# Layer-normed butterfly feed-forward, causal sixteen-head attention, then the feed-forward again

A Trainium2 kernel in Tile, and a series of changes to it. Each change is traced through the code, then its result is given.

The kernel builds dense up and down weights from butterfly factors, then handles the sequence in chunks of 512 rows. Each `part_a` lane normalises, runs `ffn` and stores q and k splits and v to DRAM tiles; each `part_c` lane projects the attention output and runs `ffn` again. `s_stream` finds row maxima of the scores and `st_stream` computes transposed scores, their exponentials and the product with v, sharing six `kring` key tiles. The Python functions `drive`, `s_to` and `put` interleave these generators by a modelled clock `now`, which fixes the order in which the code is issued. Tile then orders the engines by data and by slots, with four "x" banks, three "s" banks and one accumulator bank in PSUM.

## The inputs

The reference program's inputs, by name, type and shape:

~~~text
L0_attn_x: float32 [1, 4096, 256]
L0_attn_WQ: float32 [16, 16, 256]
L0_attn_WK: float32 [16, 16, 256]
L0_attn_WV: float32 [16, 16, 256]
L0_attn_WO: float32 [16, 256, 16]
L0_ffn_W_exp: float32 [256, 1024]
L0_ffn_b_exp: float32 [1024]
L0_ffn_up_weights: float32 [10, 512, 2, 2]
L0_ffn_up_bias: float32 [1024]
L0_ffn_down_weights: float32 [10, 512, 2, 2]
L0_ffn_W_con: float32 [1024, 256]
L0_ffn_b_con: float32 [256]
L0_ffn_down_bias: float32 [256]
~~~

## The kernel

This version passes the check below.

~~~python
from contextlib import ExitStack
import numpy as np
import concourse.bass as bass
import concourse.tile as tile
from concourse import mybir
from concourse._compat import with_exitstack
F32 = mybir.dt.float32
F32R = mybir.dt.float32r
BF16 = mybir.dt.bfloat16
AF = mybir.ActivationFunctionType
ALU = mybir.AluOpType
AX = mybir.AxisListType
P = 128
D = 256
HID = 1024
NH = 16
CH = 512
NST = 10
NEG = -1.0e30
LEAD = 24
PMD = 2.0
SRATE = 0.6
NPRE = 3
PND = 2.5
LFRAC = 0.6
NK = 6
NXT = 5
LASTF = 0.0
AVH = 3
NS = 3
@with_exitstack
def kernel_body(
    ctx: ExitStack,
    tc: tile.TileContext,
    x: bass.AP,
    wexp: bass.AP,
    wcon: bass.AP,
    bfly: bass.AP,
    upb: bass.AP,
    brow: bass.AP,
    wproj: bass.AP,
    cmat: bass.AP,
    cmask: bass.AP,
    out: bass.AP,
):
    nc = tc.nc
    NCH = x.shape[0] // CH
    cpool = ctx.enter_context(tc.tile_pool(name="cpool", bufs=1))
    dpool = ctx.enter_context(tc.tile_pool(name="dpool", bufs=1, space=bass.MemoryType.DRAM))
    ps = ctx.enter_context(tc.tile_pool(name="ps", bufs=1, space=bass.MemoryType.PSUM))
    psav = ctx.enter_context(tc.tile_pool(name="psav", bufs=1, space=bass.MemoryType.PSUM))
    def bank(name, tag="x", dt=F32):
        return ps.tile([P, CH], dt, tag=tag, name=name, bufs={"x": 7 - NS, "s": NS}[tag])
    tables = {"cur": None, "last": {}, "n": 0}
    def after(ins, others, reason):
        for o in others:
            tc.add_manual_dep(
                ins.ins, o.ins.name, mybir.DependencyInfo(mybir.DependencyClass.NoSync, mybir.DependencyReason.DATA), reason=reason
            )
    def act(ins, table=None):
        if table is None:
            return ins
        if tables["cur"] != table:
            tables["prev"] = tables["last"].get(tables["cur"], [])[-24:]
            tables["last"][table] = []
            tables["cur"] = table
        after(ins, tables["prev"], "table")
        tables["last"][table].append(ins)
        return ins
    ident = cpool.tile([P, P], F32, tag="ident", name="ident")
    identb = cpool.tile([P, P], BF16, tag="identb", name="identb")
    mask = cpool.tile([P, CH], F32, tag="mask", name="mask")
    hb = cpool.tile([P, D], F32, tag="hb", name="hb")
    mhalf = cpool.tile([P, 4], F32, tag="mhalf", name="mhalf")
    ones = cpool.tile([3, 4, CH], BF16, tag="ones", name="ones")
    beff = cpool.tile([P, 8], F32, tag="beff", name="beff")
    wup_h = cpool.tile([P, 2, HID], F32R, tag="wup_h", name="wup_h")
    wup_l = cpool.tile([P, 2, HID], F32R, tag="wup_l", name="wup_l")
    wdn_h = cpool.tile([P, 8, D], F32R, tag="wdn_h", name="wdn_h")
    wdn_l = cpool.tile([P, 8, D], F32R, tag="wdn_l", name="wdn_l")
    wp_h = cpool.tile([P, 4, 2, D], F32R, tag="wp_h", name="wp_h")
    wp_l = cpool.tile([P, 4, 2, D], F32R, tag="wp_l", name="wp_l")
    avb = [psav.tile([P, CH], F32, tag=f"av{i}", name=f"av{i}") for i in range(1)]
    kd = [[dpool.tile([96, 8, CH], BF16, tag=f"kd{c}_{h}", name=f"kd{c}_{h}") for h in range(2)] for c in range(NCH)]
    qd = [[dpool.tile([96, 8, CH], BF16, tag=f"qd{c}_{h}", name=f"qd{c}_{h}") for h in range(2)] for c in range(NCH)]
    vd = [dpool.tile([P, 4, 4, 4, 17], F32, tag=f"vd{c}", name=f"vd{c}") for c in range(NCH)]
    w0 = ctx.enter_context(tc.tile_pool(name="w0", bufs=1))
    def xhatT(src, name):
        st = w0.tile([P, 4, 6], F32, tag="st", name=f"st{name}", bufs=2)
        mv = w0.tile([P, 4, 2], F32, tag="mv", name=f"mv{name}", bufs=2)
        ve = w0.tile([P, 4], F32, tag="ve", name=f"ve{name}", bufs=2)
        rs = w0.tile([P, 4], F32, tag="rs", name=f"rs{name}", bufs=2)
        for t in range(4):
            nc.vector.bn_stats(st[:, t, :], src[:, t, :])
            nc.vector.bn_aggr(mv[:, t, :], st[:, t, :])
        nc.gpsimd.tensor_scalar(ve, mv[:, :, 1], 1e-5, None, op0=ALU.add)
        nc.gpsimd.tensor_tensor(rs, ve, mhalf, ALU.pow)
        yield 0.0, 3.4
        yield "want"
        xh = w0.tile([P, 4, D], F32, tag="xh", name=f"xh{name}", bufs=1)
        for t in range(4):
            nc.vector.tensor_scalar(
                xh[:, t, :], src[:, t, :], mv[:, t, 0:1], rs[:, t : t + 1], op0=ALU.subtract, op1=ALU.mult
            )
        yield 0.0, 1.6
        return (yield from transpose_split(xh, name))
    def transpose_split(src, name):
        th = w0.tile([P, 2, CH], F32R, tag="th", name=f"th{name}", bufs=2)
        tl = w0.tile([P, 2, CH], F32R, tag="tl", name=f"tl{name}", bufs=2)
        for kc in range(2):
            pp = bank(f"ptr{name}{kc}")
            for t in range(4):
                nc.tensor.transpose(pp[:, t * P : (t + 1) * P], src[:, t, kc * P : (kc + 1) * P], ident)
            act(nc.scalar.activation(th[:, kc, :], pp, AF.Identity))
            nc.vector.tensor_tensor(tl[:, kc, :], pp, th[:, kc, :].bitcast(F32), ALU.subtract)
            yield 0.45, 0.0
        yield 0.0, 1.5
        return th, tl
    def prod3(dst, lhs, rhs):
        n = 0
        for kc in range(2):
            for a, b in ((0, 0), (0, 1), (1, 0)):
                nc.tensor.matmul(dst, lhs[a](kc), rhs[b](kc), start=(n == 0), stop=(n == 5))
                n += 1
    def ffn(th, tl, dst, name):
        yb = [bank(f"yb{name}{i}") for i in range(2)]
        def down(m, gh, gl):
            for t in range(4):
                o = yb[t // 2][:, (t % 2) * D : (t % 2 + 1) * D]
                tk = slice(t * P, (t + 1) * P)
                for i, (g, w) in enumerate(((gh, wdn_h), (gh, wdn_l), (gl, wdn_h))):
                    nc.tensor.matmul(
                        o,
                        g[:, tk],
                        w[:, m, :],
                        start=(m == 0 and t % 2 == 0 and i == 0),
                        stop=(m == 7 and t % 2 == 1 and i == 2),
                        skip_group_check=True,
                    )
        pend = []
        for m in range(8):
            pu = bank(f"pu{name}{m}", "x")
            ms = slice(m * P, (m + 1) * P)
            prod3(
                pu,
                [lambda k: wup_h[:, k, ms], lambda k: wup_l[:, k, ms]],
                [lambda k: th[:, k, :], lambda k: tl[:, k, :]],
            )
            g32 = w0.tile([P, CH], F32, tag="g32", name=f"g32{name}{m}", bufs=2)
            gh = w0.tile([P, CH], F32R, tag="gh", name=f"gh{name}{m}", bufs=3)
            gl = w0.tile([P, CH], F32R, tag="gl", name=f"gl{name}{m}", bufs=3)
            act(nc.scalar.activation(gh, pu, AF.Gelu, bias=beff[:, m : m + 1]), "gelu")
            act(nc.scalar.activation(g32, pu, AF.Gelu, bias=beff[:, m : m + 1]), "gelu")
            nc.gpsimd.tensor_tensor(gl, g32, gh.bitcast(F32), ALU.subtract)
            pend.append((m, gh, gl))
            if m == 7:
                slots[0] -= 1
            if m == 4:
                nc.gpsimd.tensor_tensor(dst, dst, hb.unsqueeze(1).broadcast_to([P, 4, D]), ALU.add)
            yield 1.3, 0.0
            if len(pend) == 3:
                down(*pend.pop(0))
                yield 1.3, 0.0
        for p in pend:
            down(*p)
            yield 1.3, 0.0
        for i in range(2):
            dv = dst[:, 2 * i : 2 * i + 2, :]
            nc.vector.tensor_tensor(dv, yb[i].rearrange("p (t d) -> p t d", t=2), dv, ALU.add)
        yield "done"
        yield 0.0, 1.0
    x1s = {}
    slots = [0]
    def part_a(c):
        n = f"a{c}"
        xt = w0.tile([P, 4, D], F32, tag="x", name=f"x{n}", bufs=NXT)
        nc.sync.dma_start(xt, x[c * CH : (c + 1) * CH, :].rearrange("(t p) d -> p t d", p=P))
        yield 0.0, 0.0
        th, tl = yield from xhatT(xt, n)
        yield "head"
        x1 = x1s[c] = xt
        yield from ffn(th, tl, x1, n)
        th, tl = yield from xhatT(x1, n + "b")
        xs = [lambda k: th[:, k, :], lambda k: tl[:, k, :]]
        for j in range(2):
            for half in range(2):
                pq = bank(f"pq{n}{j}{half}")
                hs = slice(half * P, (half + 1) * P)
                prod3(pq, [lambda k: wp_h[:, j, k, hs], lambda k: wp_l[:, j, k, hs]], xs)
                pt = w1.tile([P, 3, CH], BF16, tag="pt", name=f"pt{n}{j}{half}", bufs=2)
                r1 = w1.tile([P, CH], F32, tag="r1", name=f"r1{n}{j}{half}", bufs=2)
                act(nc.scalar.activation(pt[:, 0, :], pq, AF.Identity))
                nc.vector.tensor_tensor(r1, pq, pt[:, 0, :], ALU.subtract)
                act(nc.scalar.activation(pt[:, 1, :], r1, AF.Identity))
                nc.gpsimd.tensor_tensor(pt[:, 2, :], r1, pt[:, 1, :], ALU.subtract)
                d = (qd, kd)[j][c][half]
                dv = d[0:96].rearrange("(r k) h q -> (k h) r q", k=16)
                if j == 1:
                    nc.sync.dma_start(dv[:, 0:3, :], pt)
                    nc.sync.dma_start(dv[:, 3:5, :], pt[:, 0:2, :])
                    nc.sync.dma_start(dv[:, 5, :], pt[:, 0, :])
                else:
                    nc.sync.dma_start(dv[:, 0:3, :], pt[:, 0:1, :].broadcast_to([P, 3, CH]))
                    nc.sync.dma_start(dv[:, 3:5, :], pt[:, 1:2, :].broadcast_to([P, 2, CH]))
                    nc.sync.dma_start(dv[:, 5, :], pt[:, 2, :])
                yield 1.3, 0.3
        vs = w1.tile([P, 4, 4, 4, 17], F32, tag="vs", name=f"vs{n}", bufs=1)
        nc.gpsimd.memset(vs[:, :, :, :, 16], 1.0)
        for i in range(2):
            pv = bank(f"pv{n}{i}")
            for tt in range(2):
                t = 2 * i + tt
                tk = slice(t * P, (t + 1) * P)
                o = pv[:, tt * D : (tt + 1) * D]
                k = 0
                for kc in range(2):
                    for a, b in ((th, wp_h), (th, wp_l), (tl, wp_h)):
                        nc.tensor.matmul(
                            o, a[:, kc, tk], b[:, 2, kc, :], start=(tt == 0 and k == 0), stop=(tt == 1 and k == 5), skip_group_check=True
                        )
                        k += 1
                act(
                    nc.scalar.activation(
                        vs[:, :, t, :, 0:16], o.rearrange("p (g h v) -> p g h v", g=4, h=4), AF.Identity
                    )
                )
            yield 1.4, 0.3
        nc.sync.dma_start(vd[c], vs)
        slots[0] -= 1
        yield 0.0, 0.0
    attns = {}
    def part_c(c):
        n = f"c{c}"
        yield "want"
        th, tl = yield from transpose_split(attns.pop(c), n)
        x1 = x1s.pop(c)
        x2 = x1
        for i in range(2):
            po = bank(f"po{n}{i}")
            for tt in range(2):
                t = 2 * i + tt
                tk = slice(t * P, (t + 1) * P)
                o = po[:, tt * D : (tt + 1) * D]
                k = 0
                for kc in range(2):
                    for a, b in ((th, wp_h), (th, wp_l), (tl, wp_h)):
                        nc.tensor.matmul(
                            o, a[:, kc, tk], b[:, 3, kc, :], start=(tt == 0 and k == 0), stop=(tt == 1 and k == 5), skip_group_check=True
                        )
                        k += 1
            nc.vector.tensor_tensor(
                x2[:, 2 * i : 2 * i + 2, :], po.rearrange("p (t d) -> p t d", t=2), x1[:, 2 * i : 2 * i + 2, :], ALU.add
            )
            yield 1.4, 0.3
        slots[0] -= 1
        th, tl = yield from xhatT(x2, n + "b")
        yield "head"
        yield from ffn(th, tl, x2, n)
        nc.sync.dma_start(out[c * CH : (c + 1) * CH, :].rearrange("(t p) d -> p t d", p=P), x2)
        yield 0.0, 0.0
    kring = []
    kpos = [0]
    qtiles = {}
    def load_k(c, g, kc, which):
        kt = kring[kpos[0] % NK]
        kpos[0] += 1
        h0 = (g % 2) * 4
        nc.sync.dma_start(kt[0:96], kd[kc][g // 2][:, h0 : h0 + 4, :])
        return kt
    def s_stream(c, g):
        qt = w1.tile([99, 4, CH], BF16, tag="qt", name=f"qt{c}_{g}", bufs=3)
        h0 = (g % 2) * 4
        nc.sync.dma_start(qt[0:96], qd[c][g // 2][:, h0 : h0 + 4, :])
        qtiles[c, g] = qt
        mx = w1.tile([P, 4, 4, NCH], F32, tag="mx", name=f"mx{c}_{g}", bufs=2)
        for kc in range(c + 1):
            kt = load_k(c, g, kc, "s")
            for t in range(4):
                for h in range(4):
                    sp = bank(f"s{c}_{g}_{kc}_{t}_{h}", "s")
                    w = CH if kc < c else (t + 1) * P
                    nc.tensor.matmul(sp[:, :w], qt[0:96, h, t * P : (t + 1) * P], kt[0:96, h, :w], start=True, stop=True)
                    if kc < c:
                        nc.vector.tensor_reduce(out=mx[:, t, h, kc : kc + 1], in_=sp, axis=AX.X, op=ALU.max)
                    else:
                        jk = w1.tile([P, CH], BF16, tag="jk", name="jk", bufs=3)
                        nc.vector.tensor_tensor_reduce(
                            out=jk[:, :w],
                            in0=sp[:, :w],
                            in1=mask[:, CH - w : CH],
                            scale=1.0,
                            scalar=NEG,
                            op0=ALU.add,
                            op1=ALU.max,
                            accum_out=mx[:, t, h, kc : kc + 1],
                        )
                    yield
        nm = w1.tile([P, 4, 4], F32, tag="nm", name=f"nm{c}_{g}", bufs=2)
        r1 = w1.tile([P, 4, 4], F32, tag="nr1", name=f"nr1{c}_{g}", bufs=2)
        mp = w1.tile([P, 4, 3, 4], BF16, tag="mp", name=f"mp{c}_{g}", bufs=2)
        if c == 0:
            nc.gpsimd.tensor_scalar(nm, mx[:, :, :, 0], -1.0, None, op0=ALU.mult)
        else:
            nc.vector.tensor_reduce(out=nm, in_=mx[:, :, :, : c + 1], axis=AX.X, op=ALU.max, negate=True)
        nc.gpsimd.tensor_copy(mp[:, :, 0, :], nm)
        nc.gpsimd.tensor_tensor(r1, nm, mp[:, :, 0, :], ALU.subtract)
        nc.gpsimd.tensor_copy(mp[:, :, 1, :], r1)
        nc.gpsimd.tensor_tensor(mp[:, :, 2, :], r1, mp[:, :, 1, :], ALU.subtract)
        def rows():
            pm = bank(f"pm{c}_{g}", "x", BF16)
            for t in range(4):
                nc.tensor.transpose(pm[:12, t * P : (t + 1) * P], mp[:, t].rearrange("p r h -> p (r h)"), identb)
            mt = w1.tile([12, CH], BF16, tag="mt", name=f"mt{c}_{g}", bufs=2)
            act(nc.scalar.activation(mt, pm[:12, :], AF.Identity))
            for r in range(3):
                nc.sync.dma_start(qt[96 + r : 97 + r, :, :], mt[4 * r : 4 * r + 4, :])
        defer(PMD, ("pm", c, g), rows)
        yield
    def st_stream(c, g):
        qt = qtiles.pop((c, g))
        av = avb[(4 * c + g) % len(avb)]
        nkb = 4 * (c + 1)
        kt = vt = None
        def avmm(kb, ptiles, vt):
            off = max(0, kb - 4 * c) * P
            for h in range(4):
                nc.tensor.matmul(
                    av[32 * h : 32 * h + 17, off:],
                    vt[:, kb % 4, h, :],
                    ptiles[h][:, : CH - off],
                    start=(kb == 0),
                    stop=(kb == nkb - 1),
                    tile_position=(0, 32 * h),
                    skip_group_check=True,
                )
        pend = None
        for kb in range(nkb):
            kc = kb // 4
            if kb % 4 == 0:
                kt = load_k(c, g, kc, "t")
                vt = w1.tile([P, 4, 4, 17], F32, tag="vt", name=f"vt{c}_{g}_{kc}", bufs=3)
                nc.sync.dma_start(vt, vd[kc][:, g])
            off = max(0, kb - 4 * c) * P
            w = CH - off
            pts = []
            for h in range(4):
                sp = bank(f"st{c}_{g}_{kb}_{h}", "x")
                nc.tensor.matmul(
                    sp[:, :w], kt[:, h, (kb % 4) * P : (kb % 4 + 1) * P], qt[:, h, off:], start=True, stop=True
                )
                pt = w1.tile([P, CH], F32, tag="p", name=f"p{c}_{g}_{kb}_{h}", bufs=8)
                act(nc.scalar.activation(pt[:, :w], sp[:, :w], AF.Exp, scale=0.25), "exp")
                if kb >= 4 * c:
                    nc.gpsimd.affine_select(pt[:, :P], pt[:, :P], [[1, P]], ALU.is_ge, 0.0, base=0, channel_multiplier=-1)
                pts.append(pt)
                if h == AVH and pend is not None:
                    yield 0.43
                    avmm(*pend)
                    yield 0.91
                elif h != 0 and h != 2:
                    yield 0.43
            pend = (kb, pts, vt)
        avmm(*pend)
        yield 0.91
        ev = w1.tile([P, CH], F32, tag="ev", name=f"ev{c}_{g}", bufs=2)
        act(nc.scalar.activation(ev, av, AF.Identity))
        def normalize():
            if g == 0:
                attns[c] = w1.tile([P, 4, D], F32, tag="attn", name=f"attn{c}", bufs=2)
            pn = bank(f"pn{c}_{g}")
            for t in range(4):
                nc.tensor.transpose(pn[:, t * P : (t + 1) * P], ev[:, t * P : (t + 1) * P], ident)
            pv = pn.rearrange("p (t h v) -> p t h v", t=4, h=4)
            rc = w1.tile([P, 4, 4], F32, tag="rc", name=f"rc{c}_{g}", bufs=2)
            nc.vector.reciprocal(rc, pv[:, :, :, 16])
            nc.vector.tensor_tensor(
                attns[c][:, :, g * 64 : (g + 1) * 64].rearrange("p t (h v) -> p t h v", h=4),
                pv[:, :, :, 0:16],
                rc.unsqueeze(3).broadcast_to([P, 4, 4, 16]),
                ALU.mult,
            )
        defer(PND, ("pn", c, g), normalize)
        yield 0.0
    now = [0.0]
    deferred = []
    def defer(delay, key, fn):
        deferred.append((now[0] + delay, key, fn))
    def flush(match=None):
        for d in list(deferred):
            if d[0] <= now[0] or (match is not None and match(d[1])):
                deferred.remove(d)
                d[2]()
    phases = [[(c, g) for g in range(4) for c in range(min(2, NCH))]]
    phases += [[(c, g) for g in range(4)] for c in range(2, NCH)]
    groups = [x for p in phases for x in p]
    s_units = [16 * (c + 1) + 1 for c, _ in groups]
    pend = []
    def s_all():
        for c, g in groups:
            drive(pend, lambda: fa[c].state == "end")
            yield from s_stream(c, g)
    s_iter = s_all()
    s_done = 0
    def s_to(pos):
        nonlocal s_done
        while s_done < pos:
            if next(s_iter, "end") == "end":
                s_done = 1 << 30
            else:
                s_done += 1
    class Lane:
        def __init__(self, gen, left, start=None):
            self.gen, self.start = gen, start
            self.left = left
            self.ready, self.state = 0.0, "new"
            self.want, self.wanted = False, 0
        def step(self):
            if self.state == "new":
                self.state = "head"
                if self.start:
                    self.start()
            elif self.state == "at_ffn":
                self.state = "ffn"
            if self.want:
                self.want = False
                self.wanted += 1
                slots[0] += 1
            try:
                k = next(self.gen)
            except StopIteration:
                self.state = "end"
                return
            if k == "want":
                self.want = True
            elif k == "head":
                self.state = "at_ffn"
            elif k == "done":
                self.state = "tail"
            else:
                now[0] += k[0]
                self.left -= k[0]
                self.ready = now[0] + k[1]
    def may(f, lanes):
        if f.state == "end" or f.ready > now[0]:
            return False
        if f.state == "at_ffn" and any(o.state == "ffn" for o in lanes):
            return False
        if not f.want:
            return True
        if slots[0] >= 2:
            return False
        before = lanes[: lanes.index(f)]
        return slots[0] == 0 or not any(o.state == "tail" and o.wanted < 2 for o in before)
    def drive(lanes, goal, tick=lambda: None):
        while not goal():
            ready = [f for f in lanes if may(f, lanes)]
            if not ready:
                now[0] = min(f.ready for f in lanes if f.state != "end" and f.ready > now[0])
                continue
            heads = [f for f in ready if f.state in ("new", "head")]
            (heads or ready)[0].step()
            flush()
            tick()
    fa = [Lane(part_a(c), 31.0) for c in range(NCH)]
    fc = [
        Lane(part_c(c), 26.0, lambda c=c: flush(lambda k: k[0] == "pn" and k[1] == c))
        for c in range(NCH)
    ]
    with tc.tile_pool(name="prep", bufs=1) as prep, tc.tile_pool(name="prep2", bufs=2) as prep2:
        sel = prep.tile([P, 7, 2, P], F32, tag="sel", name="sel")
        bf = prep.tile([P, 2, NST, 8, 2], F32, tag="bf", name="bf")
        we = prep.tile([P, 8, D + 1], F32, tag="we", name="we")
        wc = prep.tile([P, 8, D], F32, tag="wc", name="wc")
        ub = prep.tile([P, 8], F32, tag="ub", name="ub")
        wp = prep.tile([P, 4, 2, D], F32, tag="wp", name="wp")
        br = prep.tile([P, 2, D], F32, tag="br", name="br")
        nc.sync.dma_start(bf, bfly)
        nc.sync.dma_start(sel, cmat[:, P:].rearrange("p (t b q) -> p t b q", t=7, b=2))
        nc.sync.dma_start(wc, wcon)
        nc.sync.dma_start(we, wexp)
        nc.sync.dma_start(ident, cmat[:, :P])
        fa[0].step()
        nc.sync.dma_start(ub, upb)
        nc.sync.dma_start(br[:, 0, :], brow[0:1, :].broadcast_to([P, D]))
        nc.sync.dma_start(br[:, 1, :], brow[1:2, :].broadcast_to([P, D]))
        nc.sync.dma_start(wp, wproj)
        nc.sync.dma_start(mask, cmask)
        nc.gpsimd.memset(mhalf, -0.5)
        nc.gpsimd.memset(ones, 1.0)
        for a in avb:
            nc.vector.memset(a, 0.0)
        def chain(w, order):
            up = order[0] == 0
            cur = prep2.tile([P, 8, P], F32, tag=f"t{w}", name=f"t{w}_0")
            nc.vector.tensor_copy(cur[:, :, 0:2], bf[:, w, order[0], :, :])
            n = 2
            for t in order[1:]:
                new = prep2.tile([P, 8, P], F32, tag=f"t{w}", name=f"t{w}_{t}")
                for b in range(2):
                    pp = bank("pp", "sx"[w])
                    pv = pp[:, : 8 * n].rearrange("p (c j) -> p c j", c=8)
                    nc.tensor.matmul(pv, sel[:, t, b, :], cur[:, :, :n], start=True, stop=True)
                    o = new[:, :, b * n : (b + 1) * n] if up else new[:, :, b : b + 2 * n - 1 : 2]
                    nc.vector.tensor_tensor(o, pv, bf[:, w, t, :, b : b + 1].broadcast_to([P, 8, n]), ALU.mult)
                cur = new
                n *= 2
            return cur
        def cross(src, dst, n, w, t):
            s = 1 << (t - 7)
            for c in range(8):
                b = (c >> (t - 7)) & 1
                tmp = prep2.tile([P, D + 1], F32, tag=f"tb{w}", name="tb", bufs=4)
                nc.scalar.activation(tmp[:, :n], src[:, c, :n], AF.Copy, scale=bf[:, w, t, c, b : b + 1])
                nc.vector.scalar_tensor_tensor(
                    dst[:, c, :n], src[:, c ^ s, :n], bf[:, w, t, c, 1 - b : 2 - b], tmp[:, :n], op0=ALU.mult, op1=ALU.add
                )
        tup = chain(0, [6, 5, 4, 3, 2, 1, 0])
        tdn = chain(1, [0, 1, 2, 3, 4, 5, 6])
        u = prep.tile([P, 8, D + 1], F32, tag="u", name="u")
        for c in range(8):
            pp = bank("pu", "s")
            nc.tensor.matmul(pp[:, : D + 1], tup[:, c, :], we[:, c, :], start=True, stop=True)
            nc.scalar.activation(u[:, c, :], pp[:, : D + 1], AF.Identity)
        cross(u, we, D + 1, 0, 7)
        cross(we, u, D + 1, 0, 8)
        cross(u, we, D + 1, 0, 9)
        u = we
        nc.vector.tensor_tensor(beff, u[:, :, D], ub, ALU.add)
        for m4 in range(2):
            for kc in range(2):
                pp = bank("pt", "s")
                for j in range(4):
                    nc.tensor.transpose(pp[:, j * P : (j + 1) * P], u[:, 4 * m4 + j, kc * P : (kc + 1) * P], ident)
                sl = slice(m4 * CH, (m4 + 1) * CH)
                nc.scalar.activation(wup_h[:, kc, sl], pp, AF.Identity)
                nc.vector.tensor_tensor(wup_l[:, kc, sl], pp, wup_h[:, kc, sl].bitcast(F32), ALU.subtract)
        drive(fa[:1], lambda: fa[0].state == "at_ffn")
        v = prep.tile([P, 8, D], F32, tag="v", name="v")
        cross(wc, v, D, 1, 9)
        cross(v, wc, D, 1, 8)
        cross(wc, v, D, 1, 7)
        for c in range(8):
            pp = bank("pd", "s")
            nc.tensor.matmul(pp[:, :D], tdn[:, c, :], v[:, c, :D], start=True, stop=True)
            wt = prep2.tile([P, D], F32, tag="wt", name="wt")
            nc.scalar.activation(wt, pp[:, :D], AF.Copy, scale=0.5)
            nc.scalar.activation(wdn_h[:, c, :], pp[:, :D], AF.Copy, scale=0.5)
            nc.gpsimd.tensor_tensor(wdn_l[:, c, :], wt, wdn_h[:, c, :].bitcast(F32), ALU.subtract)
        hb2 = prep.tile([P, D], F32, tag="hb2", name="hb2")
        nc.vector.tensor_tensor(hb2, br[:, 0, :], br[:, 1, :], ALU.add)
        nc.vector.tensor_scalar_mul(hb, hb2, 0.5)
        nc.vector.tensor_copy(identb, ident)
        drive(fa[:2], lambda: fa[0].state in ("tail", "end"))
        for j in range(4):
            nc.scalar.activation(wp_h[:, j], wp[:, j], AF.Identity)
            nc.gpsimd.tensor_tensor(wp_l[:, j], wp[:, j], wp_h[:, j].bitcast(F32), ALU.subtract)
    w1 = ctx.enter_context(tc.tile_pool(name="w1", bufs=1))
    for i in range(NK):
        kt = w1.tile([99, 4, CH], BF16, tag=f"kt{i}", name=f"kt{i}")
        nc.sync.dma_start(kt[96:99], ones)
        kring.append(kt)
    since = [None]
    def early():
        if fa[0].state != "end":
            return
        if since[0] is None:
            since[0] = now[0]
        n = s_units[0] if fa[min(1, NCH - 1)].state != "end" else sum(s_units[:2])
        s_to(min(n, int((now[0] - since[0]) / SRATE)))
    n = min(NPRE, NCH)
    drive(fa[:n], lambda: fa[0].state == "end" and fa[n - 1].state in ("tail", "end"), early)
    pend += [f for f in fa[:n] if f.state != "end"]
    s_to(s_units[0])
    i = 0
    s_start = 0
    for p, members in enumerate(phases):
        last = p + 1 == len(phases)
        if p == 0:
            pend += fa[n:4]
        else:
            pend += [fc[p]] if p > 1 else fc[:2]
            pend += fa[p + 3 : p + 4]
        t_fill = sum(f.left for f in pend)
        done = 0.0
        total = sum(4 * (c + 1) * 1.78 for c, _ in members)
        el = -total * LASTF if last else 0.0
        for c, g in members:
            s_start += s_units[i]
            i += 1
            nxt = s_units[i] if i < len(groups) else 0
            s_to(s_start)
            flush(lambda k: k == ("pm", c, g))
            lead = min(LEAD, LFRAC * nxt)
            share = 4 * (c + 1) * 1.78
            span = share * (1 + t_fill / total)
            eg = 0.0
            t0 = now[0]
            def s_adv():
                f = min(1.0, max((now[0] - t0) / span, eg / share))
                s_to(s_start + nxt * f + lead)
            def put(f):
                nonlocal done
                t1 = now[0]
                f.step()
                done += now[0] - t1
                flush()
                s_adv()
            for cost in st_stream(c, g):
                now[0] += cost
                el += cost
                eg += cost
                flush()
                s_adv()
                while pend and done < t_fill * el / max(total, el):
                    free = [f for f in pend if may(f, pend)]
                    if free and free[0] is not pend[0]:
                        free = [f for f in free if f.state in ("new", "head")]
                    if not free:
                        break
                    f = free[0]
                    if f.state == "at_ffn" and len(pend) > 1 and pend[1].state in ("new", "head"):
                        if may(pend[1], pend):
                            f = pend[1]
                        elif pend[1].ready > now[0]:
                            break
                    put(f)
                    while f.state == "ffn":
                        put(f)
                    pend[:] = [f for f in pend if f.state != "end"]
    flush(lambda k: True)
    pend.append(fc[NCH - 1])
    if NCH == 2:
        pend.insert(0, fc[0])
    drive(pend, lambda: all(f.state == "end" for f in pend))
def _layout(i):
    f = np.float32
    g = lambda n: np.asarray(i[n])
    x = g("L0_attn_x")[0]
    we = np.concatenate([g("L0_ffn_W_exp").T, g("L0_ffn_b_exp")[:, None]], 1).reshape(8, P, D + 1).transpose(1, 0, 2)
    wc = g("L0_ffn_W_con").reshape(8, P, D).transpose(1, 0, 2)
    def scal(w, transposed):
        i = np.arange(HID)
        o = np.empty((NST, HID, 2), w.dtype)
        for t in range(NST):
            s = 1 << t
            k = (i // (2 * s)) * s + i % s
            r = (i >> t) & 1
            for b in range(2):
                o[t, :, b] = w[t, k, b, r] if transposed(t) else w[t, k, r, b]
        return o.reshape(NST, 8, P, 2).transpose(2, 0, 1, 3)
    bfly = np.stack(
        [scal(g("L0_ffn_up_weights"), lambda t: t < 7), scal(g("L0_ffn_down_weights"), lambda t: t >= 7)], 1
    )
    upb = g("L0_ffn_up_bias").reshape(8, P).T
    brow = np.stack([g("L0_ffn_b_con"), g("L0_ffn_down_bias")])
    qk = lambda w: w.reshape(2, 8, 16, D).transpose(3, 0, 2, 1).reshape(D, D)
    wv = g("L0_attn_WV").reshape(D, D).T
    wo = g("L0_attn_WO").transpose(0, 2, 1).reshape(D, D)
    wproj = np.stack([qk(g("L0_attn_WQ")), qk(g("L0_attn_WK")), wv, wo]).reshape(4, 2, P, D).transpose(2, 0, 1, 3)
    eye = np.eye(P, dtype=f)
    i = np.arange(P)
    sel = [eye[:, (i & ~(1 << t)) | (b << t)] for t in range(7) for b in range(2)]
    cmat = np.concatenate([eye] + sel, 1)
    cmask = np.zeros((P, CH), f)
    cmask[:, CH - P :] = np.where(np.arange(P)[None, :] <= np.arange(P)[:, None], 0.0, NEG)
    r = dict(x=x, wexp=we, wcon=wc, bfly=bfly, upb=upb, brow=brow, wproj=wproj, cmat=cmat, cmask=cmask)
    return {k: np.ascontiguousarray(v) for k, v in r.items()}
def kernel(**inputs):
    import concourse.bacc as _bacc
    from concourse.bass_utils import run_bass_kernel_spmd as _run
    nc = _bacc.Bacc("TRN2", target_bir_lowering=False, num_devices=1)
    arrays, args = {}, []
    for name, a in _layout(inputs).items():
        arrays[f"in_{name}"] = a
        args.append(nc.dram_tensor(f"in_{name}", a.shape, mybir.dt.from_np(a.dtype), kind="ExternalInput").ap())
    shape = arrays["in_x"].shape
    args.append(nc.dram_tensor("out", shape, F32, kind="ExternalOutput").ap())
    with tile.TileContext(nc) as tc:
        kernel_body(tc, *args)
    r = _run(nc, [arrays], core_ids=[0])
    return r.results[0]["out"].reshape(1, *shape)
~~~

## The check

Each version is built for the chip and then run in the instruction-level simulator with its race detector on. The run must end, and the outputs must be finite and agree with the reference within bounds. A version can fail by a data race (a PSUM bank conflict among them), a semaphore race, a deadlock, NaN or inf, wrong values, a read of memory that it has not written, or a refusal by the build. The simulator fills memory that was never written with NaN and refuses most reads of bytes that still belong to an earlier tile. Tile gives a tile its slot at its first write; tiles of one tag take their slots in the order in which the code first writes them, while other ready work may be reordered; a deadlock over slots is found when the kernel is built.

## Change 1, to the kernel above

~~~diff
--- before.py
+++ after.py
@@ -90,14 +90,13 @@
         mv = w0.tile([P, 4, 2], F32, tag="mv", name=f"mv{name}", bufs=2)
         ve = w0.tile([P, 4], F32, tag="ve", name=f"ve{name}", bufs=2)
         rs = w0.tile([P, 4], F32, tag="rs", name=f"rs{name}", bufs=2)
+        xh = w0.tile([P, 4, D], F32, tag="xh", name=f"xh{name}", bufs=1)
         for t in range(4):
             nc.vector.bn_stats(st[:, t, :], src[:, t, :])
             nc.vector.bn_aggr(mv[:, t, :], st[:, t, :])
         nc.gpsimd.tensor_scalar(ve, mv[:, :, 1], 1e-5, None, op0=ALU.add)
         nc.gpsimd.tensor_tensor(rs, ve, mhalf, ALU.pow)
         yield 0.0, 3.4
-        yield "want"
-        xh = w0.tile([P, 4, D], F32, tag="xh", name=f"xh{name}", bufs=1)
         for t in range(4):
             nc.vector.tensor_scalar(
                 xh[:, t, :], src[:, t, :], mv[:, t, 0:1], rs[:, t : t + 1], op0=ALU.subtract, op1=ALU.mult
~~~

The change moves the `xh` tile() call to the top of `xhatT` and removes that function's `yield "want"`, while the `slots[0] -= 1` lines and `may` stay. Two things are to be checked: whether `may`, with the remaining requests and decrements of `slots`, always leaves `drive` a lane to step, and whether no third `th`/`tl` pair is written before the code has issued an earlier pair's last reader.

Only `part_c` still yields `"want"`. A `part_a` lane takes two from `slots[0]` and adds none, and `fc[c]` enters `pend` after `fa[c]` has ended, so `slots[0] >= 2` never holds. Otherwise a request waits on an earlier lane in `"tail"`, and a lane at `"at_ffn"` on one in `"ffn"`. Both of those can step, so `drive` always has a lane.

`drive(fa[:n], ...)` starts at a time T with lane 0 in `"tail"`, lane 1 at `"at_ffn"` with its pair written, and lane 2 new. At T+6.5 lane 1 has issued `m` 0 to 3 and lane 2 writes a second pair. At T+7.4 lane 0's second `xhatT` writes a third, while `m` 4 to 7 must still read lane 1's pair.

Lane 0's two `ptr` tiles hold two of four `"x"` banks until their copy into `th` gets a slot. Lane 1's `yb` tiles hold the others until its `ffn` ends. Its `pu` of `m` = 4, written after both `ptr`, finds no bank, so `m` = 7 never frees the pair.

Verdict: it deadlocks.

Result: the version deadlocked.

~~~text
DeadlockException: Deadlock detected!
Tile xa5_7434 (needed by I-7435, InstDMACopy from kernel.py::176) is waiting for a slot of tag 'x' of pool 'w0' (bufs=5); all of that tag's slots are held by xa0_141, xa1_525, xa2_792, xa3_1737, xa4_4543.
Tile vsa1_1505 (needed by I-1506, InstMemset from kernel.py::207) is waiting for a slot of tag 'vs' of pool 'w1' (bufs=1); all of that tag's slots are held by vsa0_1070.
Tile tha0b_914 (needed by I-921, InstActivation from kernel.py::113) is waiting for a slot of tag 'th' of pool 'w0' (bufs=2); all of that tag's slots are held by tha1_612, tha2_898.
Tile pua14_942 (needed by I-943, InstMatmult from kernel.py::122) is waiting for a slot of tag 'x' of pool 'ps' (bufs=4); all of that tag's slots are held by ptra0b0_916, ptra0b1_923, yba10_809, yba11_810.
[cut]
~~~

## Change 2, to the kernel above

~~~diff
--- before.py
+++ after.py
@@ -90,14 +90,13 @@
         mv = w0.tile([P, 4, 2], F32, tag="mv", name=f"mv{name}", bufs=2)
         ve = w0.tile([P, 4], F32, tag="ve", name=f"ve{name}", bufs=2)
         rs = w0.tile([P, 4], F32, tag="rs", name=f"rs{name}", bufs=2)
+        xh = w0.tile([P, 4, D], F32, tag="xh", name=f"xh{name}", bufs=1)
         for t in range(4):
             nc.vector.bn_stats(st[:, t, :], src[:, t, :])
             nc.vector.bn_aggr(mv[:, t, :], st[:, t, :])
         nc.gpsimd.tensor_scalar(ve, mv[:, :, 1], 1e-5, None, op0=ALU.add)
         nc.gpsimd.tensor_tensor(rs, ve, mhalf, ALU.pow)
         yield 0.0, 3.4
-        yield "want"
-        xh = w0.tile([P, 4, D], F32, tag="xh", name=f"xh{name}", bufs=1)
         for t in range(4):
             nc.vector.tensor_scalar(
                 xh[:, t, :], src[:, t, :], mv[:, t, 0:1], rs[:, t : t + 1], op0=ALU.subtract, op1=ALU.mult
@@ -153,8 +152,6 @@
             act(nc.scalar.activation(g32, pu, AF.Gelu, bias=beff[:, m : m + 1]), "gelu")
             nc.gpsimd.tensor_tensor(gl, g32, gh.bitcast(F32), ALU.subtract)
             pend.append((m, gh, gl))
-            if m == 7:
-                slots[0] -= 1
             if m == 4:
                 nc.gpsimd.tensor_tensor(dst, dst, hb.unsqueeze(1).broadcast_to([P, 4, D]), ALU.add)
             yield 1.3, 0.0
@@ -170,7 +167,6 @@
         yield "done"
         yield 0.0, 1.0
     x1s = {}
-    slots = [0]
     def part_a(c):
         n = f"a{c}"
         xt = w0.tile([P, 4, D], F32, tag="x", name=f"x{n}", bufs=NXT)
@@ -226,12 +222,10 @@
                 )
             yield 1.4, 0.3
         nc.sync.dma_start(vd[c], vs)
-        slots[0] -= 1
         yield 0.0, 0.0
     attns = {}
     def part_c(c):
         n = f"c{c}"
-        yield "want"
         th, tl = yield from transpose_split(attns.pop(c), n)
         x1 = x1s.pop(c)
         x2 = x1
@@ -252,7 +246,6 @@
                 x2[:, 2 * i : 2 * i + 2, :], po.rearrange("p (t d) -> p t d", t=2), x1[:, 2 * i : 2 * i + 2, :], ALU.add
             )
             yield 1.4, 0.3
-        slots[0] -= 1
         th, tl = yield from xhatT(x2, n + "b")
         yield "head"
         yield from ffn(th, tl, x2, n)
@@ -413,7 +406,6 @@
             self.gen, self.start = gen, start
             self.left = left
             self.ready, self.state = 0.0, "new"
-            self.want, self.wanted = False, 0
         def step(self):
             if self.state == "new":
                 self.state = "head"
@@ -421,18 +413,12 @@
                     self.start()
             elif self.state == "at_ffn":
                 self.state = "ffn"
-            if self.want:
-                self.want = False
-                self.wanted += 1
-                slots[0] += 1
             try:
                 k = next(self.gen)
             except StopIteration:
                 self.state = "end"
                 return
-            if k == "want":
-                self.want = True
-            elif k == "head":
+            if k == "head":
                 self.state = "at_ffn"
             elif k == "done":
                 self.state = "tail"
@@ -440,22 +426,13 @@
                 now[0] += k[0]
                 self.left -= k[0]
                 self.ready = now[0] + k[1]
-    def may(f, lanes):
-        if f.state == "end" or f.ready > now[0]:
-            return False
-        if f.state == "at_ffn" and any(o.state == "ffn" for o in lanes):
-            return False
-        if not f.want:
-            return True
-        if slots[0] >= 2:
-            return False
-        before = lanes[: lanes.index(f)]
-        return slots[0] == 0 or not any(o.state == "tail" and o.wanted < 2 for o in before)
     def drive(lanes, goal, tick=lambda: None):
         while not goal():
-            ready = [f for f in lanes if may(f, lanes)]
+            busy = any(f.state == "ffn" for f in lanes)
+            free = [f for f in lanes if f.state != "end" and not (f.state == "at_ffn" and busy)]
+            ready = [f for f in free if f.ready <= now[0]]
             if not ready:
-                now[0] = min(f.ready for f in lanes if f.state != "end" and f.ready > now[0])
+                now[0] = min(f.ready for f in free)
                 continue
             heads = [f for f in ready if f.state in ("new", "head")]
             (heads or ready)[0].step()
@@ -612,16 +589,16 @@
                 flush()
                 s_adv()
                 while pend and done < t_fill * el / max(total, el):
-                    free = [f for f in pend if may(f, pend)]
+                    free = [f for f in pend if f.ready <= now[0] and f.state != "end"]
                     if free and free[0] is not pend[0]:
                         free = [f for f in free if f.state in ("new", "head")]
                     if not free:
                         break
                     f = free[0]
                     if f.state == "at_ffn" and len(pend) > 1 and pend[1].state in ("new", "head"):
-                        if may(pend[1], pend):
+                        if pend[1].ready <= now[0]:
                             f = pend[1]
-                        elif pend[1].ready > now[0]:
+                        else:
                             break
                     put(f)
                     while f.state == "ffn":
~~~

The change removes the `want`/`slots` admission and `may`, so lanes are chosen by `ready` and `state` alone, and moves the `xh` tile() call up. Two things are to be checked: whether at most one lane at a time is inside `ffn`, holding its `yb` banks, and whether each `th`/`tl` pair's last reader is issued before a third pair of those two-slot tags is first written.

`drive` sets `busy` when any lane is in `"ffn"` and then keeps every `"at_ffn"` lane out of `free`. In `drive(fa[:n], ...)` lane 1 enters `ffn` first and alone; lane 2 must wait for its `"done"`. Its two `yb` tiles hold two of the four `"x"` banks from the first `down` until the final adds, so the first place holds in that call.

`th` and `tl` have two slots. The call begins, at T, with lane 0 in `"tail"`, lane 1's pair written and lane 2 new. Lane 2's transposes are due at 3.9 + 1.6 = T+5.5; lane 1's steps of 1.3 admit them at T+6.5. Lane 0's second `xhatT` is due at T+6.8 and writes a third pair at T+7.4. Lane 1 has issued `m` 0 to 3, and `m` 4 to 7 still read its pair.

The third pair waits for that slot. Its sources, lane 0's two `ptr` tiles, stay unread and with `yb` fill all four banks. Lane 1's `pu` for `m` = 4 follows them in tag `"x"` and gets none, so `m` = 7 is never reached.

Verdict: it deadlocks.

Result: the version deadlocked.

~~~text
DeadlockException: Deadlock detected!
Tile xa5_7434 (needed by I-7435, InstDMACopy from kernel.py::173) is waiting for a slot of tag 'x' of pool 'w0' (bufs=5); all of that tag's slots are held by xa0_141, xa1_525, xa2_792, xa3_1737, xa4_4543.
Tile vsa1_1505 (needed by I-1506, InstMemset from kernel.py::204) is waiting for a slot of tag 'vs' of pool 'w1' (bufs=1); all of that tag's slots are held by vsa0_1070.
Tile tha0b_914 (needed by I-921, InstActivation from kernel.py::113) is waiting for a slot of tag 'th' of pool 'w0' (bufs=2); all of that tag's slots are held by tha1_612, tha2_898.
Tile pua14_942 (needed by I-943, InstMatmult from kernel.py::122) is waiting for a slot of tag 'x' of pool 'ps' (bufs=4); all of that tag's slots are held by ptra0b0_916, ptra0b1_923, yba10_809, yba11_810.
[cut]
~~~

## Change 3, to the kernel above

~~~diff
--- before.py
+++ after.py
@@ -19,14 +19,11 @@
 NEG = -1.0e30
 LEAD = 24
 PMD = 2.0
-SRATE = 0.6
+BACK = 3.0
 NPRE = 3
-PND = 2.5
-LFRAC = 0.6
+PND = 3.5
 NK = 6
 NXT = 5
-LASTF = 0.0
-AVH = 3
 NS = 3
 @with_exitstack
 def kernel_body(
@@ -85,6 +82,11 @@
     qd = [[dpool.tile([96, 8, CH], BF16, tag=f"qd{c}_{h}", name=f"qd{c}_{h}") for h in range(2)] for c in range(NCH)]
     vd = [dpool.tile([P, 4, 4, 4, 17], F32, tag=f"vd{c}", name=f"vd{c}") for c in range(NCH)]
     w0 = ctx.enter_context(tc.tile_pool(name="w0", bufs=1))
+    now = [0.0]
+    vec = [0.0]
+    deferred = []
+    def dve(t):
+        vec[0] = max(vec[0], now[0]) + t
     def xhatT(src, name):
         st = w0.tile([P, 4, 6], F32, tag="st", name=f"st{name}", bufs=2)
         mv = w0.tile([P, 4, 2], F32, tag="mv", name=f"mv{name}", bufs=2)
@@ -95,14 +97,16 @@
             nc.vector.bn_aggr(mv[:, t, :], st[:, t, :])
         nc.gpsimd.tensor_scalar(ve, mv[:, :, 1], 1e-5, None, op0=ALU.add)
         nc.gpsimd.tensor_tensor(rs, ve, mhalf, ALU.pow)
-        yield 0.0, 3.4
+        dve(1.65)
+        yield 0.0, vec[0] - now[0] + 1.75
         yield "want"
         xh = w0.tile([P, 4, D], F32, tag="xh", name=f"xh{name}", bufs=1)
         for t in range(4):
             nc.vector.tensor_scalar(
                 xh[:, t, :], src[:, t, :], mv[:, t, 0:1], rs[:, t : t + 1], op0=ALU.subtract, op1=ALU.mult
             )
-        yield 0.0, 1.6
+        dve(1.3)
+        yield 0.0, vec[0] - now[0] + 0.3
         return (yield from transpose_split(xh, name))
     def transpose_split(src, name):
         th = w0.tile([P, 2, CH], F32R, tag="th", name=f"th{name}", bufs=2)
@@ -113,8 +117,10 @@
                 nc.tensor.transpose(pp[:, t * P : (t + 1) * P], src[:, t, kc * P : (kc + 1) * P], ident)
             act(nc.scalar.activation(th[:, kc, :], pp, AF.Identity))
             nc.vector.tensor_tensor(tl[:, kc, :], pp, th[:, kc, :].bitcast(F32), ALU.subtract)
-            yield 0.45, 0.0
-        yield 0.0, 1.5
+            now[0] += 0.45
+            dve(0.6)
+            yield 0.0, 0.0
+        yield 0.0, max(1.5, vec[0] - now[0])
         return th, tl
     def prod3(dst, lhs, rhs):
         n = 0
@@ -167,8 +173,9 @@
         for i in range(2):
             dv = dst[:, 2 * i : 2 * i + 2, :]
             nc.vector.tensor_tensor(dv, yb[i].rearrange("p (t d) -> p t d", t=2), dv, ALU.add)
+            dve(0.6)
         yield "done"
-        yield 0.0, 1.0
+        yield 0.0, vec[0] - now[0]
     x1s = {}
     slots = [0]
     def part_a(c):
@@ -314,7 +321,8 @@
             act(nc.scalar.activation(mt, pm[:12, :], AF.Identity))
             for r in range(3):
                 nc.sync.dma_start(qt[96 + r : 97 + r, :, :], mt[4 * r : 4 * r + 4, :])
-        defer(PMD, ("pm", c, g), rows)
+        dve(0.1)
+        defer(vec[0] - now[0] + PMD, ("pm", c, g), rows)
         yield
     def st_stream(c, g):
         qt = qtiles.pop((c, g))
@@ -353,7 +361,7 @@
                 if kb >= 4 * c:
                     nc.gpsimd.affine_select(pt[:, :P], pt[:, :P], [[1, P]], ALU.is_ge, 0.0, base=0, channel_multiplier=-1)
                 pts.append(pt)
-                if h == AVH and pend is not None:
+                if h == 3 and pend is not None:
                     yield 0.43
                     avmm(*pend)
                     yield 0.91
@@ -381,8 +389,6 @@
             )
         defer(PND, ("pn", c, g), normalize)
         yield 0.0
-    now = [0.0]
-    deferred = []
     def defer(delay, key, fn):
         deferred.append((now[0] + delay, key, fn))
     def flush(match=None):
@@ -401,9 +407,9 @@
             yield from s_stream(c, g)
     s_iter = s_all()
     s_done = 0
-    def s_to(pos):
+    def s_to(pos, back=None):
         nonlocal s_done
-        while s_done < pos:
+        while s_done < pos and (back is None or vec[0] < now[0] + back):
             if next(s_iter, "end") == "end":
                 s_done = 1 << 30
             else:
@@ -559,14 +565,11 @@
         kt = w1.tile([99, 4, CH], BF16, tag=f"kt{i}", name=f"kt{i}")
         nc.sync.dma_start(kt[96:99], ones)
         kring.append(kt)
-    since = [None]
     def early():
         if fa[0].state != "end":
             return
-        if since[0] is None:
-            since[0] = now[0]
         n = s_units[0] if fa[min(1, NCH - 1)].state != "end" else sum(s_units[:2])
-        s_to(min(n, int((now[0] - since[0]) / SRATE)))
+        s_to(n, BACK)
     n = min(NPRE, NCH)
     drive(fa[:n], lambda: fa[0].state == "end" and fa[n - 1].state in ("tail", "end"), early)
     pend += [f for f in fa[:n] if f.state != "end"]
@@ -574,7 +577,6 @@
     i = 0
     s_start = 0
     for p, members in enumerate(phases):
-        last = p + 1 == len(phases)
         if p == 0:
             pend += fa[n:4]
         else:
@@ -583,21 +585,21 @@
         t_fill = sum(f.left for f in pend)
         done = 0.0
         total = sum(4 * (c + 1) * 1.78 for c, _ in members)
-        el = -total * LASTF if last else 0.0
+        el = 0.0
         for c, g in members:
             s_start += s_units[i]
             i += 1
             nxt = s_units[i] if i < len(groups) else 0
             s_to(s_start)
             flush(lambda k: k == ("pm", c, g))
-            lead = min(LEAD, LFRAC * nxt)
+            lead = min(LEAD, nxt)
             share = 4 * (c + 1) * 1.78
-            span = share * (1 + t_fill / total)
+            span = share * (1 + t_fill / total) + 0.213 * nxt
             eg = 0.0
             t0 = now[0]
             def s_adv():
                 f = min(1.0, max((now[0] - t0) / span, eg / share))
-                s_to(s_start + nxt * f + lead)
+                s_to(s_start + nxt * f + lead, BACK)
             def put(f):
                 nonlocal done
                 t1 = now[0]
~~~

The change adds a modelled vector clock `vec`, which sets lane waits and, through `BACK`, limits `s_to`, and it retunes `lead`, `span` and `PND`. Two things are to be checked: whether fewer than `NK` later `load_k` calls precede the last matmul that reads each `kring` tile, and whether a fourth `qt` is first written only after the oldest one's readers in `st_stream` are issued.

`kpos[0] % NK` returns to a tile after six calls. An `st_stream` tile is read over four `kb` trips, while only `s_stream` loads, once per 16 units; six loads need 81 units. For c up to 1 the whole group spans at most 49 + 24 = 73. For larger c, `lead` is already run or, where `BACK` held it, adds at most 24. Four trips add 7.1 to `now` and one unbroken `ffn` 20.8; 27.9 against a `span` of 35.2 (c = 2, `nxt` = 65, fill left out) moves 52 units, four loads; with those 24 it is 76, still under 81. Conversely, with c of 2 or more, `eg / share` moves about 16 units per `st_stream` load, and 20.8 is under three such loads, so an `s_stream` tile sees at most four, or five with a `BACK` hold. A tile for a group with c = 0 or 1 meets at most four loads of the groups before its own. No tile is replaced early.

During group i the target ends at most 24 units into group i+2, which has 33 or more, except a c = 0 group of 17. There seven units of group i+3 can be issued early, and their `qt` waits for its slot. The readers left in `st_stream` need `"x"` banks and loaded tiles; those units use `"s"` banks and `mx`. The readers proceed and free the slot.

Verdict: it passes the check.

Result: the version passed the check.

## Change 4, on top of change 3

~~~diff
--- before.py
+++ after.py
@@ -92,21 +92,18 @@
         mv = w0.tile([P, 4, 2], F32, tag="mv", name=f"mv{name}", bufs=2)
         ve = w0.tile([P, 4], F32, tag="ve", name=f"ve{name}", bufs=2)
         rs = w0.tile([P, 4], F32, tag="rs", name=f"rs{name}", bufs=2)
+        xh = w0.tile([P, 4, D], F32, tag="xh", name=f"xh{name}", bufs=1)
         for t in range(4):
             nc.vector.bn_stats(st[:, t, :], src[:, t, :])
             nc.vector.bn_aggr(mv[:, t, :], st[:, t, :])
         nc.gpsimd.tensor_scalar(ve, mv[:, :, 1], 1e-5, None, op0=ALU.add)
         nc.gpsimd.tensor_tensor(rs, ve, mhalf, ALU.pow)
-        dve(1.65)
-        yield 0.0, vec[0] - now[0] + 1.75
-        yield "want"
-        xh = w0.tile([P, 4, D], F32, tag="xh", name=f"xh{name}", bufs=1)
+        yield 0.0, 3.4
         for t in range(4):
             nc.vector.tensor_scalar(
                 xh[:, t, :], src[:, t, :], mv[:, t, 0:1], rs[:, t : t + 1], op0=ALU.subtract, op1=ALU.mult
             )
-        dve(1.3)
-        yield 0.0, vec[0] - now[0] + 0.3
+        yield 0.0, 1.6
         return (yield from transpose_split(xh, name))
     def transpose_split(src, name):
         th = w0.tile([P, 2, CH], F32R, tag="th", name=f"th{name}", bufs=2)
@@ -210,6 +207,7 @@
                     nc.sync.dma_start(dv[:, 0:3, :], pt[:, 0:1, :].broadcast_to([P, 3, CH]))
                     nc.sync.dma_start(dv[:, 3:5, :], pt[:, 1:2, :].broadcast_to([P, 2, CH]))
                     nc.sync.dma_start(dv[:, 5, :], pt[:, 2, :])
+                dve(0.6)
                 yield 1.3, 0.3
         vs = w1.tile([P, 4, 4, 4, 17], F32, tag="vs", name=f"vs{n}", bufs=1)
         nc.gpsimd.memset(vs[:, :, :, :, 16], 1.0)
@@ -301,6 +299,8 @@
                             op1=ALU.max,
                             accum_out=mx[:, t, h, kc : kc + 1],
                         )
+                    dve((0.62 if kc < c else 0.08 + 0.135 * (t + 1)))
+                    now[0] += 0.213 if kc < c else 0.053 * (t + 1)
                     yield
         nm = w1.tile([P, 4, 4], F32, tag="nm", name=f"nm{c}_{g}", bufs=2)
         r1 = w1.tile([P, 4, 4], F32, tag="nr1", name=f"nr1{c}_{g}", bufs=2)
~~~

The change removes `yield "want"` from `xhatT`, restores its fixed waits, moves the `xh` tile() call up, and makes `s_stream` advance `vec` and `now`. Two things are to be checked: whether no third `th`/`tl` pair is written before an earlier pair's last reader is issued, and whether `s_to` under `BACK` keeps every `kring` tile unreplaced until its last matmul.

`th` and `tl` have two slots, and no request from `part_a` now guards them; moving the `xh` call changes nothing, since a slot is taken at the first write. `drive(fa[:n], ...)` starts at T with lane 0 in `"tail"`, lane 1 at `"at_ffn"` with its pair written, and lane 2 new. Lane 2 waits 3.4 and 1.6 and writes its pair at T+6.5. Lane 0's second `xhatT` starts at T+1.3 and writes a third pair at T+7.4. Lane 1 has issued `m` 0 to 3, so `m` 4 to 7 still read its pair.

The third pair waits for lane 1's slot. Lane 0's two `ptr` tiles, its sources, stay in two of four `"x"` banks; lane 1's `yb` tiles fill the other two until its `ffn` ends. The `pu` of `m` = 4, next in that tag, has no bank, so `m` = 7 cannot free the slot. The circle is closed.

`early` returns while `fa[0].state != "end"`, and lane 0 is still in its second `xhatT`. No `load_k` call precedes the blocked instructions, so `kring` takes no part.

Verdict: it deadlocks.

Result: the version deadlocked.

~~~text
DeadlockException: Deadlock detected!
Tile xa5_7356 (needed by I-7357, InstDMACopy from kernel.py::181) is waiting for a slot of tag 'x' of pool 'w0' (bufs=5); all of that tag's slots are held by xa0_141, xa1_525, xa2_792, xa3_1639, xa4_4428.
Tile vsa1_1518 (needed by I-1519, InstMemset from kernel.py::213) is waiting for a slot of tag 'vs' of pool 'w1' (bufs=1); all of that tag's slots are held by vsa0_1070.
Tile tha0b_914 (needed by I-921, InstActivation from kernel.py::115) is waiting for a slot of tag 'th' of pool 'w0' (bufs=2); all of that tag's slots are held by tha1_612, tha2_898.
Tile pua14_942 (needed by I-943, InstMatmult from kernel.py::126) is waiting for a slot of tag 'x' of pool 'ps' (bufs=4); all of that tag's slots are held by ptra0b0_916, ptra0b1_923, yba10_809, yba11_810.
[cut]
~~~
